# A change to a kernel

A Trainium2 kernel in raw Bass. Each change is traced through the code before it is run; then its result is given, and at the end why.

## The inputs

From the reference program:

~~~python
kernel_name = 'mk_gnn_preln_d1_gnn_r32_bf7e59'
~~~

The reference program's inputs, by name, type and shape:

~~~text
x: float32 [3125, 128]
src: int32 [103125]
dst: int32 [103125]
L0_gnn_Wq: float32 [2, 128, 128]
L0_gnn_bq: float32 [2, 128]
L0_gnn_Wk: float32 [2, 128, 128]
L0_gnn_bk: float32 [2, 128]
L0_gnn_Wv: float32 [2, 128, 128]
L0_gnn_bv: float32 [2, 128]
L0_gnn_Wo: float32 [2, 128, 128]
L0_gnn_bo: float32 [2, 128]
L0_gnn_Wpos: float32 [2, 128, 128]
L0_gnn_bpos: float32 [2, 128]
L0_gnn_Wdeg: float32 [2, 1, 128]
L0_gnn_bdeg: float32 [2, 128]
L0_gnn_ln1_g: float32 [2, 128]
L0_gnn_ln1_b: float32 [2, 128]
L0_gnn_ln2_g: float32 [2, 128]
L0_gnn_ln2_b: float32 [2, 128]
L0_gnn_W1: float32 [2, 128, 512]
L0_gnn_b1: float32 [2, 512]
L0_gnn_W2: float32 [2, 512, 128]
L0_gnn_b2: float32 [2, 128]
~~~

## The kernel

This version passes the check below. Parts that the changes do not touch are left out, as marked.

~~~python
from contextlib import ExitStack
import numpy as np
import concourse.bass as bass
from concourse import mybir
F32 = mybir.dt.float32
BF16 = mybir.dt.bfloat16
I32 = mybir.dt.int32
U32 = mybir.dt.uint32
U8 = mybir.dt.uint8
ALU = mybir.AluOpType
ACT = mybir.ActivationFunctionType
AX = mybir.AxisListType.X
ENG = mybir.EngineType
P = 128
N, D, H, L, FF = 3125, 128, 8, 2, 512
# ... lines 16 to 18 left out
NP = BLOCKS * P
TAIL = N - (BLOCKS - 1) * P
TILES = -(-E // P)
G = 4
# ... lines 23 to 26 left out
SEAM_GROUPS = SEAMS // G
MAIN_GROUPS = -(-(TILES - SEAMS) // G)
GROUPS = SEAM_GROUPS + MAIN_GROUPS
MAIN = MAIN_GROUPS * G
TILES_P = SEAMS + MAIN
HOTS = 2 * SEAM_GROUPS + MAIN_GROUPS
ROW_END, ROW_BEGIN, ROW_MAIN = 0, 32, 32 + SEAMS
SC = -(-(ROW_MAIN + MAIN) // P)
# ... lines 35 to 43 left out
KV = 2 * D
AGG = D + H
LO = 64
HI = NP // LO
# ... lines 48 to 50 left out
CHUNKS = [(sum(CHUNK_SIZES[:c]), size) for c, size in enumerate(CHUNK_SIZES)]
NCH = len(CHUNKS)
CB = max(CHUNK_SIZES)
def ready(c):
    last = CHUNKS[c][0] + CHUNKS[c][1]
    return GROUPS if last == BLOCKS else SEAM_GROUPS - (-(last * (MAIN - 2) // RANKED) // G)
# ... lines 57 to 74 left out
KV_EARLY = 4
KV_ORDER = [k for i in range(KV_EARLY) for k in (i, KV_EARLY + i)] + list(range(2 * KV_EARLY, len(KV_PAIRS)))
HALVES = [(0, 12), (12, BLOCKS)]
ROW_GROUPS = [24 + 17 * i for i in range(11)]
ROWS_A_SLOT = 8
ROW_SLOTS = -(-P // ROWS_A_SLOT)
ROW_TILE = G - 1
ROW_PARTS = 4
# ... lines 83 to 105 left out
def gathers(n):
    return min(G, TILES - n % GROUPS * G)
PICK_GROUPS = [36 + 27 * i for i in range(7)]
PICKS = 2
PICK_AHEAD = BLOCKS + 3
def by_pick(n):
    return n % GROUPS in PICK_GROUPS
def pick_turn(n):
    l, g = step_of(n)
    return l * len(PICK_GROUPS) + PICK_GROUPS.index(g)
def pick_at(n):
    l, g = step_of(n)
    for i, to in enumerate(PICK_GROUPS):
        if 0 <= g - (to - PICK_AHEAD) < BLOCKS:
            return l * len(PICK_GROUPS) + i, g - (to - PICK_AHEAD)
    return None, None
def pick_group(k):
    l, i = divmod(k, len(PICK_GROUPS))
    return l * GROUPS + PICK_GROUPS[i]
def by_rows(n):
    return n % GROUPS in ROW_GROUPS
def pool_gathers(n):
    return gathers(n) - by_rows(n) - PICKS * by_pick(n)
def row_turn(n):
    l, g = step_of(n)
    return l * len(ROW_GROUPS) + ROW_GROUPS.index(g)
def is_seam(n):
    return n % GROUPS < SEAM_GROUPS
def row_of(n, at_begin=False):
    g = n % GROUPS
    if g < SEAM_GROUPS:
        return (ROW_BEGIN if at_begin else ROW_END) + g * G
    return ROW_MAIN + (g - SEAM_GROUPS) * G
# ... lines 139 to 141 left out
def group_of(m):
    l, h = divmod(m, HOTS)
    return l * GROUPS + (h // 2 if h < 2 * SEAM_GROUPS else h - SEAM_GROUPS)
def sums(n):
    return G + 1 if is_seam(n) else gathers(n)
# ... lines 147 to 152 left out
def turn_numbers():
# ... lines 154 to 175 left out
    for phase in range(1, L + 1):
        for s in range(SLOTS):
            for c in range(NCH):
# ... lines 179 to 191 left out
                if phase < L:
                    if at == PE_LN1:
                        use(phase, c, "ln1", a)
                    elif at == PE_QKV and c == NCH - 1:
                        use(phase, c, "p0", 5)
                        use(phase, c, "p1", 7)
                        use(phase, c, "pq", b)
                    elif at == PE_QKV:
                        use(phase, c, "p0", a)
                        use(phase, c, "p1", b)
# ... lines 202 to 205 left out
def build(nc, x_in, src_flat, src_tiles, dst_tiles, dst_last, weights, out):
    with ExitStack() as ctx:
        def sb(name, shape, dt=F32):
            return ctx.enter_context(nc.sbuf_tensor(name, shape, dt))
        def sem(name):
            return ctx.enter_context(nc.semaphore(name))
        bank = [ctx.enter_context(nc.psum_tensor(f"bank{i}", [P, 512], F32)) for i in range(8)]
        kv_table = [nc.dram_tensor(f"kv_table{l}", [NP, KV], F32, kind="Internal").ap() for l in range(L)]
        pick_table = nc.dram_tensor("pick_table", [len(PICK_GROUPS), PICKS * P], F32, kind="Internal").ap()
        rel_table = nc.dram_tensor("rel_table", [SC * P, P], BF16, kind="Internal").ap()
# ... lines 216 to 222 left out
        zeros = sb("zeros", [P, G * H])
# ... lines 224 to 231 left out
        kv_bias = sb("kv_bias", [P, KV])
# ... lines 233 to 241 left out
        loop_kv = sb("loop_kv", [P, 2, CB, KV])
# ... lines 243 to 250 left out
        loop_nan = sb("loop_nan", [P, BLOCKS * H], U8)
        rsum = sb("rsum", [P, BLOCKS, H])
        rel = sb("rel", [P, SC * P])
        srcidx = sb("srcidx", [P, SC * P], U32)
        rankrow = sb("rankrow", [1, SC * P], I32)
        relT = sb("relT", [P, REL_BUFS, BODY, G * P], BF16)
        apart = sb("apart", [P, G * P], BF16)
        kvr = sb("kvr", [P, RING, G, KV])
        kv_rows = sb("kv_rows", [P, 2, KV])
        pick_src = sb("pick_src", [P, PICKS * P])
        pick_kv = sb("pick_kv", [P, 2, KV])
        pick_apart = sb("pick_apart", [P, PICKS * P], BF16)
        pick_hot = sb("pick_hot", [P, 2, PICKS * P])
        minus_node = sb("minus_node", [P, BLOCKS])
        row_src = sb("row_src", [ROW_PARTS, -(-len(ROW_GROUPS) // ROW_PARTS), P], I32)
        onehot = sb("onehot", [P, OH, G, P])
        onehotT = sb("onehotT", [P, OHT, G, P])
        prod = sb("prod", [P, G, D])
        att = sb("att", [P, 2, G * H])
        attc = sb("attc", [P, 2, G * H])
        msg = sb("msg", [P, 2, G, AGG])
# ... lines 272 to 275 left out
        first = sb("first", [P, BLOCKS + 1])
        number = sb("number", [P, BLOCKS])
# ... lines 278 to 284 left out
        after = sb("after", [BLOCKS, 1])
# ... lines 286 to 292 left out
        main_no = sb("main_no", [P, SC])
        permrow = sb("permrow", [1, BLOCKS], I32)
        stepno = sb("stepno", [P, SC])
        steprank = sb("steprank", [P, SC])
        stepblock = sb("stepblock", [P, SC])
        block128 = sb("block128", [P, SC])
        tile_f = sb("tile_f", [P, SC])
        tileno = sb("tileno", [P, SC], U32)
        rankT = sb("rankT", [SC, P], I32)
# ... lines 302 to 308 left out
        ended, inside = (spare[:, P + k * SC * BLOCKS:P + (k + 1) * SC * BLOCKS].rearrange("p (c b) -> p c b", b=BLOCKS) for k in (1, 2))
# ... lines 310 to 314 left out
        xn_nat = spare[:, 0:NP].rearrange("p (b c) -> p b c", c=D)
        spare = loops[:].rearrange("p b c -> p (b c)")
        xnT_nat = spare[:, 0:NP]
        x_raw = spare[:, 0:NP].rearrange("p (b c) -> p b c", c=D)
# ... lines 319 to 321 left out
        spare = spare[:, HE:HE + 2 * SC * P]
        step_dst, step_src = (spare[:, k * SC * P:(k + 1) * SC * P].bitcast(I32) for k in range(2))
        spare = onehotT[:].rearrange("p u j e -> p (u j e)")
        step_dst_f, step_src_f = (spare[:, k * SC * P:(k + 1) * SC * P] for k in range(2))
# ... lines 326 to 332 left out
        rel_bf = prod[:].rearrange("p j d -> p (j d)")[:, 0:SC * P // 2].bitcast(BF16)
# ... lines 334 to 340 left out
        q_nat = qkv[:].rearrange("p u b c -> p u (b c)")[:, :, 0:G * D].rearrange("p u (b c) -> p u b c", c=D)
# ... lines 342 to 364 left out
        s_rows = sem("s_rows")
        s_rows_f = sem("s_rows_f")
# ... lines 367 to 396 left out
        s_zero = sem("s_zero")
        s_q_ranked = [sem(f"s_q_ranked{u}") for u in range(2)]
        s_x_ranked = sem("s_x_ranked")
        s_loop1_kv = [sem(f"s_loop1_kv{u}") for u in range(2)]
        s_loop1_att = sem("s_loop1_att")
        s_loop1_ex = sem("s_loop1_ex")
        s_loop1 = sem("s_loop1")
        s_x0 = sem("s_x0")
        s_looped = sem("s_looped")
        s_x0_added = sem("s_x0_added")
        s_full = [sem(f"s_full{k}") for k in range(8)]
        s_read = [sem(f"s_read{k}") for k in range(8)]
        s_rsum = sem("s_rsum")
        s_norm = sem("s_norm")
        s_var2 = sem("s_var2")
        s_std2 = sem("s_std2")
        s_rstd2 = sem("s_rstd2")
        s_xn2 = sem("s_xn2")
        s_var1 = sem("s_var1")
        s_std1 = sem("s_std1")
        s_rstd1 = sem("s_rstd1")
        s_xn1 = sem("s_xn1")
        s_q = sem("s_q")
        s_table = [sem(f"s_table{u}") for u in range(2)]
        s_loop_att = sem("s_loop_att")
        s_loop_ex = sem("s_loop_ex")
        s_agg0 = sem("s_agg0")
        s_out = sem("s_out")
        s_rel_bf = sem("s_rel_bf")
        s_rel_table = sem("s_rel_table")
# ... lines 427 to 432 stand in the diff
        s_pick_kv = [sem(f"s_pick_kv{u}") for u in range(2)]
        s_pick_apart = sem("s_pick_apart")
        s_pick_hot = sem("s_pick_hot")
        s_picked = sem("s_picked")
        s_pick_kept = sem("s_pick_kept")
        s_kv_rows = [sem(f"s_kv_rows{u}") for u in range(2)]
        s_oh = sem("s_oh")
        s_ohT = sem("s_ohT")
        s_qe = sem("s_qe")
        s_prod = sem("s_prod")
        s_att = sem("s_att")
        s_clip = sem("s_clip")
        s_attc = sem("s_attc")
        s_ex = sem("s_ex")
        s_den = sem("s_den")
        s_msg = sem("s_msg")
        s_agg_ps = sem("s_agg_ps")
        s_agg = sem("s_agg")
        def blocks_of(t, c):
            b0, nb = CHUNKS[c]
            return t[:, b0:b0 + nb, :]
        def bank_blocks(phase, c, what):
            return bank[TURN[phase, c, what][0]][:, 0:CHUNKS[c][1] * D].rearrange("p (b c) -> p b c", c=D)
        def bank_cols(phase, c, what):
            return bank[TURN[phase, c, what][0]][:, 0:CHUNKS[c][1] * P]
        def full(phase, c, what):
            k, before = TURN[phase, c, what]
            return s_full[k], before + 1
        def read(phase, c, what):
            k, before = TURN[phase, c, what]
# ... lines 463 to 468 left out
        def kv_of(b0, nb):
            at = [(first_b, t) for first_b, end_b, t in kv_nat if first_b <= b0 and b0 + nb <= end_b]
            first_b, t = at[0]
            return t[:, (b0 - first_b) * KV:(b0 - first_b + nb) * KV].rearrange("p (b c) -> p b c", c=KV)
# ... lines 473 to 478 left out
        def sum_ps(n, j):
            if is_seam(n):
                return bank[4 + 2 * (n % 2) + j // 3][:, j % 3 * AGG:(j % 3 + 1) * AGG]
            if j == G - 1:
                return bank[5][:, n % 2 * AGG:(n % 2 + 1) * AGG]
            return bank[4 + 2 * (n % 2)][:, j * AGG:(j + 1) * AGG]
        ex = bank[0][:, G * H:2 * G * H]
        iota_ps = bank[0][:, P:2 * P]
        picked = bank[7][:, 0:PICKS * KV]
# ... lines 488 to 490 left out
        perm_ps = bank[0][:, 3 * BLOCKS:4 * BLOCKS]
        deg_ps = bank[0][:, 2 * P:2 * P + BLOCKS]
        degsum_ps = bank[0][:, 3 * P:3 * P + 1]
        def by_block(t, n, size_of=BLOCKS):
            return t.unsqueeze(1).broadcast_to([P, n, size_of])
        def read_block_ranks(engine, b0, nb):
            return nc.values_load_multi_w_load_instructions(blockrank[0:1, b0:b0 + nb], engines=(engine,), min_val=0, max_val=BLOCKS - 1,
                                                            skip_runtime_bounds_check_because="how many blocks have fewer steps")[1]
        def read_ranks(engine, n):
            if is_seam(n):
                return read_block_ranks(engine, n % GROUPS * G, sums(n))
            return nc.values_load_multi_w_load_instructions(rankrow[0:1, row_of(n):row_of(n) + G], engines=(engine,), min_val=0, max_val=BLOCKS - 1,
                                                            skip_runtime_bounds_check_because="a count of the blocks whose steps have ended")[1]
        def read_perm(engine, b0, nb, top=BLOCKS - 1):
            return nc.values_load_multi_w_load_instructions(permrow[0:1, b0:b0 + nb], engines=(engine,), min_val=0, max_val=top,
                                                            skip_runtime_bounds_check_because="the number of the block that has a rank")[1]
        program = ctx.enter_context(nc.Block())
        @program.sync
        def _(sp):
            sp.dma_start(last_i[:], dst_last).then_inc(s_last, 16)
            sp.dma_start(src_nat, src_flat).then_inc(s_src, 16)
            by_block = x_in.rearrange("(b p) c -> p b c", p=P)
            for k in range(X_LOADS):
                blocks = slice(k * X_BLOCKS, (k + 1) * X_BLOCKS)
                sp.dma_start(x_raw[:, blocks, :], by_block[:, blocks, :]).then_inc(s_x[k], 16)
            for l in range(L):
                sp.dma_start(w[l][:], weights[l]).then_inc(s_w[l], 16)
            sp.wait_ge(s_perm, 1)
            sp.wait_ge(s_blockrank, 1)
            sp.wait_ge(*read(0, 0, "rankT"))
            sp.dma_start(rankrow[0:1, :].rearrange("a (c i) -> a c i", i=P), rankT[:].rearrange("c (a i) -> c a i", a=1)).then_inc(s_rankrow, 16)
# ... lines 522 to 532 stand in the diff
            def rel_rows(body):
                if body >= REL_BUFS:
                    sp.wait_ge(s_ohT, (body - REL_BUFS + 1) * BODY)
                group = group_of(body * BODY)
                to = relT[:, body % REL_BUFS, :, :].rearrange("p r c -> p (r c)")
                if is_seam(group):
                    ends = row_of(group) - ROW_END
                    rows_of = rel_table[ROW_END:ROW_END + 2 * (ROW_BEGIN - ROW_END), :].rearrange("(a h s) e -> a h s e", a=1, h=2)
                    sp.dma_start(to.rearrange("p (h c) -> p h c", h=2),
                                 rows_of[:, :, ends:ends + 2 * G, :].rearrange("a h s e -> a h (s e)").broadcast_to([P, 2, 2 * G * P])).then_inc(s_relT[body % REL_BUFS], 16)
                else:
# ... lines 544 to 555 stand in the diff
                if i < KV_EARLY:
                    sp.wait_ge(s_kv_early, i + 1)
                else:
# ... lines 559 to 564 stand in the diff
                for j, r in enumerate(ranks):
                    sp.dma_start(q[:, bass.ds(r, 1), :], q_nat[:, c % 2, j:j + 1, :]).then_inc(s_q_ranked[c % 2], 16)
            sp.wait_ge(s_relu, BLOCKS)
            for b0, nb in NAT:
                for j, r in enumerate(read_block_ranks(ENG.SP, b0, nb)):
                    sp.dma_start(x[:, bass.ds(r, 1), :], x_nat[:, b0 + j:b0 + j + 1, :]).then_inc(s_x_ranked, 16)
            def load_loops(c):
                b0, nb = CHUNKS[c]
                blocks = read_perm(ENG.SP, b0, nb)
                if c == 0:
                    sp.wait_ge(s_first_table, 16 * len(KV_PAIRS))
                elif c >= 2:
                    sp.wait_ge(s_loop1, c - 1)
                table = kv_table[0].rearrange("(b p) c -> p b c", p=P)
                for j, b in enumerate(blocks):
                    sp.dma_start(loop_kv[:, c % 2, j:j + 1, :], table[:, bass.ds(b, 1), :]).then_inc(s_loop1_kv[c % 2], 16)
            def load_x0():
                sp.wait_ge(s_x_ranked, 16 * BLOCKS)
                for b0, nb in NAT:
                    for j, r in enumerate(read_block_ranks(ENG.SP, b0, nb)):
                        sp.dma_start(x0[:, bass.ds(r, 1), :], by_block[:, b0 + j:b0 + j + 1, :]).then_inc(s_x0, 16)
            def store_table(l, c):
                b0, nb = CHUNKS[c]
                blocks = read_perm(ENG.SP, b0, nb)
                table = kv_table[l].rearrange("(b p) c -> p b c", p=P)
                for j, b in enumerate(blocks):
                    sp.wait_ge(*read(l, c, f"p{j}"))
                    sp.dma_start(table[:, bass.ds(b, 1), :], qkv[:, buffer(l, c), j:j + 1, D:3 * D]).then_inc(s_table[buffer(l, c)], 16)
            def store_out(c):
                b0, nb = CHUNKS[c]
                ranks = read_perm(ENG.SP, b0, min(nb, RANKED - b0), RANKED - 1)
                sp.wait_ge(*read(L, c, "y"))
                by_block = out[0:RANKED * P, :].rearrange("(b p) c -> p b c", p=P)
                for j, b in enumerate(ranks):
                    sp.dma_start(by_block[:, bass.ds(b, 1), :], x[:, b0 + j:b0 + j + 1, :]).then_inc(s_out, 16)
                if blocks_by(c) == BLOCKS:
                    sp.dma_start(out[RANKED * P:N, :], x[0:TAIL, RANKED, :]).then_inc(s_out, 16)
            def table_done(l):
                if l == 0:
                    sp.wait_ge(s_first_table, 16 * len(KV_PAIRS))
                else:
                    for u in range(2):
                        c = NCH - 1 - u
                        sp.wait_ge(s_table[buffer(l, c)], stored(l, c))
            def fetch_rows(l, i, part):
                k = l * len(ROW_GROUPS) + i
                if part == 0:
                    if i == 0:
                        table_done(l)
# ... lines 614 to 623 stand in the diff
                        if s < GROUPS and group_of((body - REL_BUFS + 1) * BODY - 1) - 1 == l * GROUPS + s:
                            rel_rows(body)
                    for i, g in enumerate(ROW_GROUPS):
                        part = s - (g - 3 - ROW_SLOTS)
                        if 0 <= part < ROW_SLOTS:
                            fetch_rows(l, i, part)
                    for c, at in parts_at(s, LATE_SP):
                        if l == 0 and s - loop1_slot(c) == SP_LOOP1:
                            load_loops(c)
                        if l + 1 < L and at == SP_TABLE:
                            store_table(l + 1, c)
                        if l + 1 == L and at == SP_OUT:
                            store_out(c)
                if l == 0:
                    load_x0()
            sp.wait_ge(s_out, 16 * BLOCKS)
        @program.gpsimd
        def _(pool):
            def iota(t, pattern, base, per_partition=0):
                pool.iota(t, pattern, base=base, channel_multiplier=per_partition, allow_small_or_imprecise_dtypes=True).then_inc(s_const, 1)
            iota(thr[:], [[P, BLOCKS - 1]], P)
            pool.memset(ones[:], 1.0).then_inc(s_const, 1)
            iota(digit, [[1, LO], [0, 2]], 0)
            iota(pinned[:, 0:RANKED], [[1, RANKED]], 0)
            pool.memset(pinned[:, RANKED:BLOCKS], 1e6).then_inc(s_const, 1)
            pool.memset(first[:, 0:1], -1.0).then_inc(s_const, 1)
            pool.memset(first[:, BLOCKS:BLOCKS + 1], float(TILES_P)).then_inc(s_const, 1)
            pool.memset(ident[:], 0.0).then_inc(s_const, 1)
            iota(plus_p[:], [[0, 1]], 0, 1)
            iota(backward[:], [[-1, BLOCKS]], BLOCKS - 1)
# ... lines 654 to 656 left out
            iota(stepno[:], [[P, SC]], 0, 1)
            iota(main_no[:], [[P, SC]], 0, 1)
            iota(number[:], [[1, BLOCKS]], 0)
# ... lines 660 to 666 left out
            pool.affine_select(out=valid[:], in_=valid[:], compare_op=ALU.is_ge, fill=0.0, base=N - 1, pattern=[[-P, BLOCKS]], channel_multiplier=-1).then_inc(s_const, 1)
            for k, rows_of in enumerate((slice(0, LO), slice(LO, 2 * LO))):
                pool.wait_ge(s_const, CONSTS - 2 + k)
                pool.tensor_copy(halves[rows_of, LO:2 * LO], ident[rows_of, rows_of]).then_inc(s_const, 1)
            pool.wait_ge(s_const, CONSTS)
            def fetch_rows(rows_of, tiles):
                for c in range(SC):
                    pool.indirect_dma_start(rows_of[:, c * P:(c + 1) * P], None, tiles, bass.IndirectOffsetOnAxis(ap=tileno[:, c:c + 1], axis=0)).then_inc(s_rows, 16)
            def split_bias():
                pool.wait_ge(*read(0, 0, "bias"))
                for k in range(PARTS):
                    pool.tensor_copy(bias_bf[:, k, :, :], bias_col[:]).then_inc(s_split, 1)
                    pool.wait_ge(s_split, 2 * k + 1)
                    if k < PARTS - 1:
                        pool.tensor_tensor(bias_col[:], bias_col[:], bias_bf[:, k, :, :], ALU.subtract).then_inc(s_split, 1)
                        pool.wait_ge(s_split, 2 * k + 2)
                pool.tensor_copy(bias_f[:], bias_bf[:].rearrange("p k l c -> p (k l c)")).then_inc(s_split, 1)
            for l in range(L):
                pool.wait_ge(s_w[l], 16)
                pool.tensor_copy(wdeg_wide[:, l, :], w[l][:, V_WDEG:V_WDEG + 1].broadcast_to([P, D])).then_inc(s_wdeg, 1)
            pool.wait_ge(s_tileno, 1)
            fetch_rows(step_dst, dst_tiles)
            fetch_rows(step_src, src_tiles)
            split_bias()
            pool.wait_ge(s_rows, 16 * 2 * SC)
            pool.tensor_copy(step_dst_f, step_dst).then_inc(s_rows_f, 1)
            pool.tensor_copy(step_src_f, step_src).then_inc(s_rows_f, 1)
            pool.wait_ge(s_rows_f, 1)
            pool.wait_ge(s_block128, 1)
            by_step = step_dst_f.rearrange("p (c e) -> p c e", e=P)
# ... lines 697 to 702 stand in the diff
            for k in (2, 3):
                pool.wait_ge(*read(0, k, "rows"))
            for n in range(L * GROUPS):
                l, g = step_of(n)
                if n == 0:
                    pool.wait_ge(s_first_table, 16 * len(KV_PAIRS))
                elif g == 0:
                    for u in range(2):
                        c = NCH - 1 - u
                        pool.wait_ge(s_table[buffer(l, c)], stored(l, c))
                if n >= RING:
                    pool.wait_ge(s_msg, n - RING + 1)
                for j in range(pool_gathers(n)):
                    step = row_of(n, at_begin=True) + j
                    pool.indirect_dma_start(kvr[:, n % RING, j, :], None, kv_table[l], bass.IndirectOffsetOnAxis(ap=srcidx[:, step:step + 1], axis=0)).then_inc(s_kv[n % RING], 16)
        @program.tensor
        def _(pe):
            def claim(phase, c, what):
                k, before = TURN[phase, c, what]
                if before:
                    pe.wait_ge(s_read[k], before)
            def use(phase, c, what):
                return bank[TURN[phase, c, what][0]]
            def bias_row(o, l, r, rows=1, begins=False):
                return pe.matmul(o, ones3[:], bias3[:, l * RC + r:l * RC + r + rows, :].rearrange("k c e -> k (c e)"), start=begins, stop=not begins)
            pe.wait_ge(s_const, COUNT_CONSTS)
            pe.wait_ge(s_count, 1)
            pe.matmul(bank[0][:, 0:BLOCKS - 1], ones[:], count[:], start=True, stop=True).then_inc(s_first_ps, 1)
            def hist_step(k):
                pe.wait_ge(s_hist_oh, k + 1)
# ... lines 733 to 763 left out
            def turn_ranks():
                pe.wait_ge(s_steprank, 1)
                claim(0, 0, "rankT")
                pe.transpose(use(0, 0, "rankT")[0:SC, 0:P], steprank[:], ident[:]).then_inc(full(0, 0, "rankT")[0], 1)
            def turn_rows(k):
                which, half = divmod(k, 2)
                rows_f = (step_dst_f, step_src_f)[which]
                pe.wait_ge(s_rows_f, (3, 2)[which])
                claim(0, k, "rows")
                for c in range(half * 4, min(SC, (half + 1) * 4)):
# ... lines 774 to 782 left out
            def keys_values(i):
# ... lines 784 to 788 left out
                for j in range(nb):
                    o = use(0, i, "kv")[:, j * KV:(j + 1) * KV]
# ... lines 791 to 794 left out
            def spread_bias():
                pe.wait_ge(s_bias3, 16 * PARTS)
                claim(0, 0, "wide")
                pe.matmul(use(0, 0, "wide")[:, 0:KV], ones3[:], bias3[:, R_QKV + 1:R_QKV + 3, :].rearrange("k c e -> k (c e)"), start=True, stop=True).then_inc(full(0, 0, "wide")[0], 1)
# ... lines 799 to 878 left out
            def project_last(phase, c):
                for j in range(CHUNKS[c][1]):
                    claim(phase, c, f"p{j}")
                    o = use(phase, c, f"p{j}")[:, 0:KV]
# ... lines 883 to 947 left out
            def edge_q(n):
                ranks = read_ranks(ENG.PE, n)
# ... lines 950 to 952 left out
                for j in range(gathers(n)):
                    for h, m in enumerate(hots(n)):
                        mm = pe.matmul(bank[2][:, j * D:(j + 1) * D], onehotT[:, m % OHT, j, :],
                                       q[:, bass.ds(ranks[j + h], 1), :].rearrange("p a c -> p (a c)"), start=h == 0, stop=h == len(hots(n)) - 1)
                mm.then_inc(s_qe, 1)
            def edge_sum(n):
# ... lines 959 to 961 left out
                for k in range(sums(n)):
                    of = [(m, k - h) for h, m in enumerate(hots(n)) if 0 <= k - h < G]
                    for m, j in of:
                        mm = pe.matmul(sum_ps(n, k), onehot[:, m % OH, j, :], msg[:, n % 2, j, :], start=(m, j) == of[0], stop=(m, j) == of[-1])
                mm.then_inc(s_agg_ps, 1)
            def pick(k, b):
# ... lines 968 to 970 left out
                if b == 0 and k % len(PICK_GROUPS) == 0:
                    pe.wait_ge(s_agg, sums_by(k // len(PICK_GROUPS) * GROUPS + SEAM_GROUPS))
                pe.wait_ge(s_pick_hot, m + 1)
                pe.wait_ge(s_pick_kv[m % 2], 16 * (m // 2 + 1))
                for j in range(PICKS):
                    mm = pe.matmul(picked[:, j * KV:(j + 1) * KV], pick_hot[:, m % 2, j * P:(j + 1) * P], pick_kv[:, m % 2, :], start=b == 0 and j == 0, stop=b == BLOCKS - 1 and j == PICKS - 1)
# ... lines 977 to 997 left out
        def _(act):
# ... lines 999 to 1037 left out
            def keep_rows(k):
                act.wait_ge(*full(0, k, "rows"))
                cols = slice(k % 2 * 4 * P, min(SC, (k % 2 + 1) * 4) * P)
# ... lines 1041 to 1068 left out
            act.copy(kv_bias[:], bank[TURN[0, 0, "wide"][0]][:, 0:KV]).then_inc(read(0, 0, "wide")[0], 1)
# ... lines 1070 to 1132 left out
            def edge_spread(n):
                for h, m in enumerate(hots(n)):
# ... lines 1135 to 1144 left out
            def pick_hots(k, b):
                m = k * BLOCKS + b
                l, i = divmod(k, len(PICK_GROUPS))
                if m >= 2:
                    act.wait_ge(s_picked, m - 1)
                if i == 0 and b == 0:
                    if l == 0:
                        act.wait_ge(s_first_table, 16 * len(KV_PAIRS))
                    else:
                        for u in range(2):
                            c = NCH - 1 - u
                            act.wait_ge(s_table[buffer(l, c)], stored(l, c))
                act.dma_start(pick_kv[:, m % 2, :], kv_table[l].rearrange("(b p) c -> b p c", p=P)[b, :, :]).then_inc(s_pick_kv[m % 2], 16)
                if b == 0:
                    act.wait_ge(s_pick_src, 16 * (k + 1))
                if m:
                    act.wait_ge(s_pick_hot, m)
                act.activation(pick_apart[:], pick_src[:], ACT.Abs, bias=minus_node[:, b:b + 1]).then_inc(s_pick_apart, 1)
                act.wait_ge(s_pick_apart, m + 1)
                act.activation(pick_hot[:, m % 2, :], pick_apart[:], ACT.Relu, bias=1.0, scale=-1.0).then_inc(s_pick_hot, 1)
                if b == BLOCKS - 1 and k + 1 < L * len(PICK_GROUPS):
                    i = (k + 1) % len(PICK_GROUPS)
                    act.dma_start(pick_src[:], pick_table[i:i + 1, :].broadcast_to([P, PICKS * P])).then_inc(s_pick_src, 16)
            def pick_keep(n):
                k = pick_turn(n)
                act.wait_ge(s_picked, BLOCKS * (k + 1))
                act.wait_ge(s_msg, n - RING + 1)
                act.copy(kvr[:, n % RING, G - PICKS:G, :].rearrange("p j c -> p (j c)"), picked).then_inc(s_pick_kept, 1)
            def edge_exp(n):
                act.wait_ge(s_attc, n + 1)
                t = gathers(n)
                act.activation(ex[:, 0:t * H], attc[:, n % 2, 0:t * H], ACT.Exp).then_inc(s_ex, 1)
                if n >= 2:
                    act.wait_ge(s_agg_ps, n - 1)
                act.activation(msg[:, n % 2, 0:t, D:AGG], attc[:, n % 2, 0:t * H].rearrange("p (j h) -> p j h", h=H), ACT.Exp).then_inc(s_den, 1)
            act.wait_ge(s_pick_table, 16 * PICKS * len(PICK_GROUPS))
            edge_spread(0)
            edge_spread(1)
            for l in range(1, L):
                keep_degree(l)
            for l in range(L):
                for s in range(SLOTS):
                    n = l * GROUPS + s
                    if s < GROUPS:
                        edge_exp(n)
                        if s + 2 < GROUPS:
                            edge_spread(n + 2)
                        k, b = pick_at(n)
                        if k is not None:
                            pick_hots(k, b)
                        if s + 2 < GROUPS and by_pick(n + 2):
                            pick_keep(n + 2)
                    dense_parts(l + 1, s)
                    if l + 1 < L and s - BASE[-1] in ACT_NEXT:
                        edge_spread((l + 1) * GROUPS + ACT_NEXT.index(s - BASE[-1]))
        @program.vector
        def _(dve):
            links = [0]
            def link(instruction):
                links[0] += 1
                instruction.then_inc(s_chain, 1)
                dve.wait_ge(s_chain, links[0])
            def hist_digit(k, oh, values, count_of):
                shape = [P, HP, count_of, 2]
                of_step = values[:, k * HT:(k + 1) * HT].rearrange("p (q e) -> p q e", e=2)
                return dve.tensor_tensor(oh[:, k % 2, :, :, :], digit[:, 0:count_of, :].unsqueeze(1).broadcast_to(shape), of_step.unsqueeze(2).broadcast_to(shape), ALU.is_equal)
            def hist_low(k):
                if k >= 2:
                    dve.wait_ge(s_hist_mm, k - 1)
# ... lines 1214 to 1216 left out
            def scale_and_shift(n, b0, b1):
# ... lines 1218 to 1220 left out
                dve.scalar_tensor_tensor(out=shift[:, b0:b1], in0=mv[:, b0:b1, 0], scalar=-1.0, in1=rstd[:, b0:b1], op0=ALU.mult, op1=ALU.mult).then_inc(s_shift, 1)
            def input_var():
                dve.wait_ge(s_squares_in, BLOCKS)
                dve.wait_ge(s_sums_in, BLOCKS)
                link(dve.tensor_scalar(mv[:, :, 0], x_sums[:, 0, :], 1.0 / D, None, ALU.mult))
                link(dve.tensor_tensor(shift[:], mv[:, :, 0], x_raw[:, :, 0], ALU.subtract))
                link(dve.tensor_tensor(shift[:], shift[:], shift[:], ALU.mult))
                dve.scalar_tensor_tensor(out=mv[:, :, 1], in0=x_sums[:, 1, :], scalar=1.0 / D, in1=shift[:], op0=ALU.mult, op1=ALU.subtract).then_inc(s_var_in, 1)
                dve.wait_ge(s_var_in, 1)
            def first_layer_var(h):
                b0, b1 = HALVES[h]
                dve.wait_ge(s_squares, b1)
                link(dve.tensor_scalar(mv[:, b0:b1, 0], x_sums[:, 0, b0:b1], 1.0 / D, None, ALU.mult))
                link(dve.tensor_tensor(shift[:, b0:b1], mv[:, b0:b1, 0], mv[:, b0:b1, 0], ALU.mult))
                dve.scalar_tensor_tensor(out=mv[:, b0:b1, 1], in0=x_sums[:, 1, b0:b1], scalar=1.0 / D, in1=shift[:, b0:b1], op0=ALU.mult, op1=ALU.subtract).then_inc(s_var0, 1)
                dve.wait_ge(s_var0, h + 1)
            def rank_blocks():
                dve.wait_ge(s_const, STEP_CONSTS)
                dve.wait_ge(s_first_ps, 1)
                link(dve.tensor_copy(first[:, 1:BLOCKS], bank[0][:, 0:BLOCKS - 1]))
                link(dve.scalar_tensor_tensor(out=size[:], in0=first[:, 1:BLOCKS + 1], scalar=-1.0, in1=first[:, 0:BLOCKS], op0=ALU.add, op1=ALU.subtract))
                link(dve.scalar_tensor_tensor(out=key[:], in0=size[:], scalar=32.0, in1=pinned[:], op0=ALU.mult, op1=ALU.add))
                link(dve.tensor_tensor(keydiag[:], key[0:BLOCKS, :], ident[0:BLOCKS, 0:BLOCKS], ALU.mult))
                link(dve.tensor_reduce(keycol[:], keydiag[:], AX, ALU.add))
                link(dve.tensor_scalar(larger[:, 0, :], key[0:BLOCKS, :], keycol[:], None, ALU.is_gt))
                link(dve.tensor_scalar(sizecol[:], keycol[:], plus_p[0:BLOCKS, :], 1.0 / 32, ALU.subtract, ALU.mult))
                dve.tensor_scalar(larger[:, 1, :], larger[:, 0, :], sizecol[:], None, ALU.mult).then_inc(s_sized, 1)
                link(dve.tensor_reduce(after[:], larger[:, 0, :], AX, ALU.add))
                dve.tensor_scalar(placed[:], backward[:], after[:], None, ALU.is_equal).then_inc(s_placed, 1)
            def place_steps():
# ... lines 1251 to 1254 left out
                link(dve.tensor_scalar(begin[:], bank[0][:, 2 * BLOCKS:3 * BLOCKS], float(ROW_MAIN), None, ALU.add))
                link(dve.tensor_tensor(end[:], begin[:], size[:], ALU.add))
                link(dve.scalar_tensor_tensor(out=ahead[:], in0=first[:, 0:BLOCKS], scalar=1.0, in1=begin[:], op0=ALU.add, op1=ALU.subtract))
                dve.wait_ge(s_const, CONSTS)
                dve.tensor_scalar(seam_of[:, 0, :], number[:], plus_p[:], float(-ROW_END), ALU.subtract, ALU.is_equal)
                link(dve.tensor_scalar(seam_of[:, 1, :], number[:], plus_p[:], float(1 - ROW_BEGIN), ALU.subtract, ALU.is_equal))
                dve.tensor_tensor(seam_tile[:, 0, :], seam_of[:, 0, :], first[:, 1:BLOCKS + 1], ALU.mult)
                link(dve.tensor_tensor(seam_tile[:, 1, :], seam_of[:, 1, :], first[:, 0:BLOCKS], ALU.mult))
                link(dve.tensor_tensor(seam_tile[:, 0, :], seam_tile[:, 0, :], seam_tile[:, 1, :], ALU.add))
                link(dve.tensor_tensor(seam_of[:, 0, :], seam_of[:, 0, :], seam_of[:, 1, :], ALU.add))
                steps = stepno[:].unsqueeze(2).broadcast_to([P, SC, BLOCKS])
                link(dve.tensor_tensor(ended, by_block(end[:], SC), steps, ALU.is_le))
                dve.tensor_reduce(steprank[:], ended, AX, ALU.add).then_inc(s_steprank, 1)
                link(dve.tensor_tensor(inside, by_block(begin[:], SC), steps, ALU.is_le))
                link(dve.tensor_tensor(inside, inside, ended, ALU.subtract))
                dve.wait_ge(s_steprank, 1)
                link(dve.tensor_tensor(ended, inside, by_block(ahead[:], SC), ALU.mult))
# ... lines 1272 to 1275 left out
                dve.tensor_scalar(tileno[:], tile_f[:], float(TILES_P - 1), None, ALU.min).then_inc(s_tileno, 1)
                link(dve.tensor_tensor(inside, inside, by_block(number[:], SC), ALU.mult))
                dve.tensor_reduce(stepblock[:], inside, AX, ALU.add).then_inc(s_stepblock, 1)
                dve.wait_ge(s_stepblock, 1)
                dve.tensor_scalar(block128[:], stepblock[:], float(P), None, ALU.mult).then_inc(s_block128, 1)
            def scale_queries():
                for l in range(L):
                    dve.wait_ge(s_w[l], 16)
                    dve.tensor_tensor(pos_bias[:, l:l + 1], w[l][:, V_POS:V_POS + 1], w[l][:, V_DEG:V_DEG + 1], ALU.add).then_inc(s_pos_bias, 1)
                    dve.tensor_scalar(w[l][:, W_QKV:W_QKV + D], w[l][:, W_QKV:W_QKV + D], HD ** -0.5, None, ALU.mult).then_inc(s_wq, 1)
                    link(dve.tensor_copy(bias_col[:, l, :], w[l][:, V_ROWS:V_ROWS + RC]))
                    link(dve.tensor_scalar(bias_col[:, l, R_QKV:R_QKV + 1], bias_col[:, l, R_QKV:R_QKV + 1], HD ** -0.5, None, ALU.mult))
# ... lines 1288 to 1297 left out
            link(dve.tensor_tensor(below, last_f[:].unsqueeze(1).broadcast_to([P, BLOCKS - 1, TC]), thr[:].unsqueeze(2).broadcast_to([P, BLOCKS - 1, TC]), ALU.is_lt))
# ... lines 1299 to 1305 left out
            for k in range(HSTEPS):
# ... lines 1307 to 1327 left out
                elif k == 12:
                    dve.wait_ge(*full(0, 0, "rankT"))
                    dve.tensor_copy(rankT[:], bank[TURN[0, 0, "rankT"][0]][0:SC, 0:P]).then_inc(read(0, 0, "rankT")[0], 1)
            def keep_early(i):
# ... lines 1332 to 1334 left out
                dve.tensor_tensor(kv_of(b0, nb), bank[k][:, 0:nb * KV].rearrange("p (b c) -> p b c", c=KV), kv_bias[:].unsqueeze(1).broadcast_to([P, nb, KV]), ALU.add).then_inc(s_read[k], 1)
            def add_degrees(i):
# ... lines 1337 to 1343 left out
                for j in range(nb):
                    of = to[:, j, :] if i < KV_EARLY else bank[k][:, j * KV:(j + 1) * KV]
                    ins = dve.scalar_tensor_tensor(out=to[:, j, :], in0=u_deg[:, 0, D:3 * D], scalar=deg[:, 0, b0 + j:b0 + j + 1], in1=of, op0=ALU.mult, op1=ALU.add)
# ... lines 1347 to 1354 left out
            dve.scalar_tensor_tensor(out=deg[:, 0, :], in0=deg_ps, scalar=1.0 - (E + N) / N, in1=valid[:], op0=ALU.add, op1=ALU.mult).then_inc(s_deg_in, 1)
# ... lines 1356 to 1360 left out
            dve.tensor_scalar(deg[:, 0, :], deg[:, 0, :], degstd[:], None, ALU.mult).then_inc(s_deg, 1)
# ... lines 1362 to 1377 left out
            def normalise(phase, c, s_root, s_inverse, s_done):
# ... lines 1379 to 1383 left out
                for j in range(nb):
                    b = b0 + j
                    dve.tensor_scalar(xn[:, buffer(phase, c), j, :], x[:, b, :], mv[:, b, 0:1], rstd[:, b:b + 1], ALU.subtract, ALU.mult).then_inc(s_done, 1)
                dve.wait_ge(s_done, (phase - 1) * BLOCKS + b0 + nb)
            def attention_norm(phase, c):
# ... lines 1389 to 1397 left out
                dve.tensor_tensor(by_head(xn[:, buffer(phase, c), 0:nb, :]), by_head(blocks_of(agg[:, :, 0:D], c)),
                                  rsum[:, b0:b0 + nb, :].unsqueeze(3).broadcast_to([P, nb, H, HD]), ALU.mult).then_inc(s_norm, 1)
# ... lines 1400 to 1406 left out
            def qkv_out(phase, c, j):
# ... lines 1408 to 1416 left out
                dve.scalar_tensor_tensor(out=qkv[:, buffer(phase, c), j, :], in0=u_deg[:, phase, :], scalar=deg[:, 1, r:r + 1], in1=bank[k][:, 0:3 * D], op0=ALU.mult, op1=ALU.add).then_inc(s_read[k], 1)
            def qkv_out_last(phase, c):
# ... lines 1419 to 1422 left out
                for j in range(nb):
                    k = TURN[phase, c, f"p{j}"][0]
                    dve.wait_ge(*full(phase, c, f"p{j}"))
                    dve.scalar_tensor_tensor(out=qkv[:, buffer(phase, c), j, D:3 * D], in0=u_deg[:, phase, D:3 * D], scalar=deg[:, 1, b0 + j:b0 + j + 1], in1=bank[k][:, 0:KV], op0=ALU.mult, op1=ALU.add).then_inc(s_read[k], 1)
                k = TURN[phase, c, "pq"][0]
                dve.wait_ge(*full(phase, c, "pq"))
                for j in range(nb):
                    ins = dve.scalar_tensor_tensor(out=qkv[:, buffer(phase, c), j, 0:D], in0=u_deg[:, phase, 0:D], scalar=deg[:, 1, b0 + j:b0 + j + 1], in1=bank[k][:, j * D:(j + 1) * D], op0=ALU.mult, op1=ALU.add)
                ins.then_inc(s_read[k], 1)
            def self_scores(queries, keys, b0, nb, s_done):
                cols = slice(b0 * H, (b0 + nb) * H)
                link(dve.tensor_tensor(prod[:, 0:nb, :], queries, keys, ALU.mult))
# ... lines 1435 to 1446 left out
            def loop_values(phase, c):
                b0, nb = CHUNKS[c]
                dve.wait_ge(s_loop_ex, turn_no(phase, c))
                dve.tensor_tensor(by_head(agg[:, b0:b0 + nb, 0:D]), by_head(qkv[:, buffer(phase, c), 0:nb, 2 * D:3 * D]),
                                  agg[:, b0:b0 + nb, D:AGG].unsqueeze(3).broadcast_to([P, nb, H, HD]), ALU.mult).then_inc(s_agg0, 1)
# ... lines 1452 to 1455 left out
            def loop1_values(c):
                b0, nb = CHUNKS[c]
                dve.wait_ge(s_loop1_ex, c + 1)
                dve.tensor_tensor(by_head(loops[:, b0:b0 + nb, 0:D]), by_head(loop_kv[:, c % 2, 0:nb, D:KV]),
                                  loops[:, b0:b0 + nb, D:AGG].unsqueeze(3).broadcast_to([P, nb, H, HD]), ALU.mult).then_inc(s_loop1, 1)
# ... lines 1461 to 1495 left out
            def edge_onehot(n):
                for h, m in enumerate(hots(n)):
                    row = row_of(n, at_begin=h == 1)
                    if m >= OH:
                        dve.wait_ge(s_agg_ps, group_of(m - OH) + 1)
                    dve.tensor_tensor(onehot[:, m % OH, :, :], iota_ps.unsqueeze(1).broadcast_to([P, G, P]),
                                      rel[:, row:row + G].unsqueeze(2).broadcast_to([P, G, P]), ALU.is_equal).then_inc(s_oh, 1)
            def edge_prod(n):
# ... lines 1504 to 1508 left out
                if by_rows(n):
                    k = row_turn(n)
                    dve.wait_ge(s_kv_rows[k % 2], 16 * P * (k // 2 + 1))
                    dve.tensor_tensor(prod[:, t, :], kv_rows[:, k % 2, 0:D], bank[2][:, t * D:(t + 1) * D], ALU.mult)
                dve.tensor_tensor(prod[:, 0:t, :], kvr[:, n % RING, 0:t, 0:D], bank[2][:, 0:t * D].rearrange("p (j c) -> p j c", c=D), ALU.mult).then_inc(s_prod, 1)
# ... lines 1514 to 1521 left out
            def edge_guard(n):
                dve.wait_ge(s_clip, n + 1)
                cols = slice(0, gathers(n) * H)
                dve.scalar_tensor_tensor(out=attc[:, n % 2, cols], in0=att[:, n % 2, cols], scalar=float("-inf"), in1=attc[:, n % 2, cols], op0=ALU.is_ge, op1=ALU.mult).then_inc(s_attc, 1)
            def edge_msg(n):
                dve.wait_ge(s_ex, n + 1)
                t = gathers(n) - by_rows(n)
                if by_rows(n):
                    dve.tensor_tensor(by_head(msg[:, n % 2, t:t + 1, 0:D]), by_head(kv_rows[:, row_turn(n) % 2:row_turn(n) % 2 + 1, D:KV]),
                                      ex[:, t * H:(t + 1) * H].rearrange("p (j h) -> p j h", h=H).unsqueeze(3).broadcast_to([P, 1, H, HD]), ALU.mult)
                dve.tensor_tensor(by_head(msg[:, n % 2, 0:t, 0:D]), by_head(kvr[:, n % RING, 0:t, D:KV]),
                                  ex[:, 0:t * H].rearrange("p (j h) -> p j h", h=H).unsqueeze(3).broadcast_to([P, t, H, HD]), ALU.mult).then_inc(s_msg, 1)
            def edge_add(n, j, ranks):
# ... lines 1535 to 1537 left out
                if not is_seam(n) and sums(n) == G:
                    j = (j - 1) % G
                target = agg[:, bass.ds(ranks[j], 1), :].rearrange("p a c -> p (a c)")
                dve.tensor_tensor(target, target, sum_ps(n, j), ALU.add).then_inc(s_agg, 1)
            def edge_iteration(n):
                g = n % GROUPS
                ranks = read_ranks(ENG.DVE, n - 2) if g >= 2 else None
# ... lines 1545 to 1556 left out
                if g >= 2 and is_seam(n - 2):
                    add(G)
# ... lines 1559 to 1562 left out
            def queries_nat(c):
# ... lines 1564 to 1568 left out
                for j in range(nb):
                    ins = dve.scalar_tensor_tensor(out=q_nat[:, c % 2, j, :], in0=u_deg[:, 0, 0:D], scalar=deg[:, 0, b0 + j:b0 + j + 1], in1=bank[k][:, j * D:(j + 1) * D], op0=ALU.mult, op1=ALU.add)
# ... lines 1571 to 1592 left out
            for l in range(L):
                if l:
                    dve.wait_ge(s_agg0, l * NCH)
                for s in range(SLOTS):
# ... lines 1597 to 1599 left out
                    elif s == GROUPS:
                        edge_msg(n - 1)
                        for k in (n - 2, n - 1):
                            ranks = read_ranks(ENG.DVE, k)
# ... lines 1604 to 1614 left out
def kernel(**inputs):
# ... lines 1616 to 1619 left out
    x_pad = np.concatenate([np.asarray(inputs["x"]), np.zeros((NP - N, D), np.float32)])
    pad = TILES_P * P - E
    src_tiles = np.concatenate([np.asarray(inputs["src"]), np.full(pad, NP - 1, np.int32)]).reshape(TILES_P, P)
    dst_tiles = np.concatenate([np.asarray(inputs["dst"]), np.full(pad, NP, np.int32)]).reshape(TILES_P, P)
    src_flat = np.concatenate([np.asarray(inputs["src"]), np.full(HE * P - E, NP - 1, np.int32)]).reshape(P, HE)
    dst_last = np.full((TC * P,), NP, np.int32)
# ... lines 1626 to 1642 left out
~~~

## The check

Each version is built for the chip and then run in the instruction-level simulator with its race detector on. The run must end, and the outputs must be finite and agree with the reference within bounds. A version can fail by a data race, a semaphore race, a deadlock, NaN or inf, wrong values, a read of memory that it has not written, or a refusal by the build. The simulator fills memory that was never written with NaN and refuses most reads of bytes that still belong to an earlier tile.

## Change 1, to the kernel above

~~~diff
--- before.py
+++ after.py
@@ -427,6 +427,7 @@
         s_relT = [sem(f"s_relT{u}") for u in range(REL_BUFS)]
         s_apart = sem("s_apart")
         s_kv = [sem(f"s_kv{r}") for r in range(RING)]
+        s_row_bytes = sem("s_row_bytes")
         s_row_src = sem("s_row_src")
         s_pick_table = sem("s_pick_table")
         s_pick_src = sem("s_pick_src")
@@ -522,11 +523,6 @@
             sp.wait_ge(*read(0, 0, "biasT"))
             for k in range(PARTS):
                 sp.dma_start(bias3[k:k + 1, :, :], bias_parts[k * L * RC:(k + 1) * L * RC, :].rearrange("c (a e) -> c a e", a=1)).then_inc(s_bias3, 16)
-            sp.wait_ge(s_rows_f, 2)
-            for i, g in enumerate(PICK_GROUPS):
-                for j in range(PICKS):
-                    c, row = divmod(row_of(g, at_begin=True) + G - PICKS + j, P)
-                    sp.dma_start(pick_table[i:i + 1, j * P:(j + 1) * P], step_src_f[row:row + 1, c * P:(c + 1) * P]).then_inc(s_pick_table, 16)
             sp.wait_ge(s_rel_bf, 1)
             sp.dma_start(rel_table.rearrange("(c p) e -> p c e", p=P), rel_bf.rearrange("p (c e) -> p c e", e=P)).then_inc(s_rel_table, 16)
             sp.wait_ge(s_rel_table, 16)
@@ -544,12 +540,6 @@
                     sp.dma_start(to, rel_table[row_of(group):row_of(group) + BODY * G, :].rearrange("(a s) e -> a (s e)", a=1).broadcast_to([P, BODY * G * P])).then_inc(s_relT[body % REL_BUFS], 16)
             for body in range(REL_BUFS):
                 rel_rows(body)
-            sp.wait_ge(s_pick_table, 16 * PICKS * len(PICK_GROUPS))
-            sp.dma_start(pick_src[:], pick_table[0:1, :].broadcast_to([P, PICKS * P])).then_inc(s_pick_src, 16)
-            sp.wait_ge(s_rows, 16 * 2 * SC)
-            for i, g in enumerate(ROW_GROUPS):
-                c, row = divmod(row_of(g, at_begin=True) + ROW_TILE, P)
-                sp.dma_start(row_src[i % ROW_PARTS:i % ROW_PARTS + 1, i // ROW_PARTS, :], step_src[row:row + 1, c * P:(c + 1) * P]).then_inc(s_row_src, 16)
             table = kv_table[0].rearrange("(b p) c -> p b c", p=P)
             for i in KV_ORDER:
                 b0, nb = KV_PAIRS[i]
@@ -559,6 +549,8 @@
                     sp.wait_ge(*read(0, i, "kv"))
                 sp.dma_start(table[:, b0:b0 + nb, :], kv_of(b0, nb)).then_inc(s_first_table, 16)
             sp.wait_ge(s_row_src, 16 * len(ROW_GROUPS))
+            sp.wait_ge(s_pick_table, 16 * PICKS * len(PICK_GROUPS))
+            sp.dma_start(pick_src[:], pick_table[0:1, :].broadcast_to([P, PICKS * P])).then_inc(s_pick_src, 16)
             for c, (b0, nb) in enumerate(NAT):
                 ranks = read_block_ranks(ENG.SP, b0, nb)
                 sp.wait_ge(*read(0, c, "q"))
@@ -614,10 +606,11 @@
                     if k >= 2:
                         sp.wait_ge(s_msg, (k - 2) // len(ROW_GROUPS) * GROUPS + ROW_GROUPS[(k - 2) % len(ROW_GROUPS)] + 1)
                 p0, p1 = part * ROWS_A_SLOT, min(P, (part + 1) * ROWS_A_SLOT)
-                nodes = nc.values_load_multi_w_load_instructions(row_src[i % ROW_PARTS:i % ROW_PARTS + 1, i // ROW_PARTS, p0:p1], engines=(ENG.SP,), min_val=0, max_val=NP - 1,
-                                                                 skip_runtime_bounds_check_because="the number of a node")[1]
+                nodes = nc.values_load_multi_w_load_instructions(row_src[i % ROW_PARTS:i % ROW_PARTS + 1, i // ROW_PARTS, p0:p1], engines=(ENG.SP,), min_val=0, max_val=(NP - 1) * KV * 4,
+                                                                 skip_runtime_bounds_check_because="the first byte of a node's row")[1]
+                table = kv_table[l].rearrange("(a n) c -> a (n c)", a=1).bitcast(U8)
                 for p, node in zip(range(p0, p1), nodes):
-                    sp.dma_start(kv_rows[p:p + 1, k % 2, :], kv_table[l][bass.ds(node, 1), :]).then_inc(s_kv_rows[k % 2], 16)
+                    sp.dma_start(kv_rows[p:p + 1, k % 2, :].bitcast(U8), table[:, bass.ds(node, KV * 4)]).then_inc(s_kv_rows[k % 2], 16)
             for l in range(L):
                 for s in range(SLOTS):
                     for body in range(REL_BUFS, L * BODIES):
@@ -697,6 +690,16 @@
             pool.tensor_tensor(by_step, by_step, block128[:].unsqueeze(2).broadcast_to([P, SC, P]), ALU.subtract).then_inc(s_rows_f, 1)
             pool.wait_ge(s_rows_f, 3)
             pool.tensor_copy(rel_bf, step_dst_f).then_inc(s_rel_bf, 1)
+            for i, g in enumerate(PICK_GROUPS):
+                for j in range(PICKS):
+                    c, row = divmod(row_of(g, at_begin=True) + G - PICKS + j, P)
+                    pool.dma_start(pick_table[i:i + 1, j * P:(j + 1) * P], step_src_f[row:row + 1, c * P:(c + 1) * P]).then_inc(s_pick_table, 16)
+            pool.wait_ge(s_rows_f, 2)
+            pool.tensor_scalar(step_src, step_src_f, float(KV * 4), None, ALU.mult).then_inc(s_row_bytes, 1)
+            pool.wait_ge(s_row_bytes, 1)
+            for i, g in enumerate(ROW_GROUPS):
+                c, row = divmod(row_of(g, at_begin=True) + ROW_TILE, P)
+                pool.dma_start(row_src[i % ROW_PARTS:i % ROW_PARTS + 1, i // ROW_PARTS, :], step_src[row:row + 1, c * P:(c + 1) * P]).then_inc(s_row_src, 16)
             for c in range(NATS):
                 pool.wait_ge(*full(0, c, "T"))
             pool.memset(agg[:], 0.0).then_inc(s_zero, 1)
~~~

### Trace

1. The hunks in order.
   - Hunk 1 adds semaphore `s_row_bytes`.
   - Hunk 2 removes from SP the wait `s_rows_f` 2 and the 14 DMAs `step_src_f` to `pick_table`.
   - Hunk 3 removes from SP the wait on `s_pick_table`, the first `pick_src` load, the wait `s_rows`, and the 11 DMAs `step_src` to `row_src`.
   - Hunk 4 puts the `s_pick_table` wait and the `pick_src` load after SP's `s_row_src` wait.
   - Hunk 5 makes `fetch_rows` treat the loaded value as a byte offset: table and `kv_rows` viewed as U8, slice `bass.ds(node, KV * 4)`.
   - Hunk 6 puts both DMA sets on the pool, with `tensor_scalar` writing `step_src` = `step_src_f` * 1024 between them.

2. Do the pool's pick DMAs read `step_src_f` before it is written? They stand after `pool.wait_ge(s_rows_f, 3)`, and the later `wait_ge(s_rows_f, 2)` comes too late to guard them. The increments of `s_rows_f` are the copy of `step_dst`, the copy of `step_src` and the subtraction into `by_step`, one each. A value of 3 needs all three, so `step_src_f` is complete before the first `pool.dma_start`. The late wait for 2 is merely redundant.

3. Indices of the pick DMAs. `PICK_GROUPS` runs 36, 63, ..., 198. `ROW_MAIN` is 32 + SEAMS, and the formulas for row and column are the same as in the removed code. Source and destination are one row of 128 F32 each, so no cast occurs. The 14 DMAs give 14 * 16 = 224, which is `16 * PICKS * len(PICK_GROUPS)`. Only the pool now increments `s_pick_table`, and both waiters, SP and ACT, ask for the full 224.

4. Who overwrites `step_src_f`, which lies in `onehotT`? `edge_spread` on ACT belongs to that buffer, and ACT has `act.wait_ge(s_pick_table, 16 * PICKS * len(PICK_GROUPS))` before `edge_spread(0)`. But the `tensor_scalar` also reads `step_src_f`, and `s_pick_table` does not count it: the pick DMAs are issued first, and their completion says nothing about the following pool compute instruction. Could ACT write `onehotT` while `tensor_scalar` still reads? ACT's `edge_spread` also needs its `hots(n)` inputs; its lines 1135 to 1144 are left out. What is printed is that `edge_spread` works from `relT`, loaded by `rel_rows` after `s_rel_table`, which follows `s_rel_bf`, and `s_rel_bf` is incremented by the instruction before the pick DMAs. None of those events follows `tensor_scalar` either. This suspicion is followed in the next step.

5. The possible orders behind `edge_spread(0)`. SP passes `s_rel_bf`, stores `rel_table`, loads `relT`; none of this waits for `s_row_bytes`. SP's first event after `tensor_scalar` is `wait_ge(s_row_src, 176)`, since the pool issues the row DMAs only after `s_row_bytes` 1. What follows that on SP is the `pick_src` load and the `q` ranking. ACT's code before `edge_spread(0)` includes `keep_rows`, the `kv_bias` copy and the left-out lines 999 to 1037, 1041 to 1068 and 1070 to 1132. If ACT waits there for something downstream of SP's `q` ranking or the pool's `s_zero` and gathers, the order is closed; otherwise only `s_pick_table` stands. The printed users of `s_zero` are left out. ACT's `s_first_table` wait is in `pick_hots`, after `edge_spread`, and `s_first_table` itself is not behind `s_row_src`: the table stores precede that wait on SP.

6. Is there another guard through the pool's own order? `tensor_scalar` on [P, SC * P] is issued after 14 SWDGE DMAs, whose completions take about 2 us each by the Trainium skill's fixed cost and overlap. The DMAs run asynchronously, so the pool can reach `tensor_scalar` before they land, and the instruction can outlast them or not. No semaphore from `tensor_scalar` other than `s_row_bytes` exists, and only the pool waits on it. A detector that checks happens-before would therefore report a read by Pool against ACT's write of `onehotT`, unless a left-out ACT wait orders them. In the code before the change, the last readers of `step_src_f` were SP's pick DMAs, counted by `s_pick_table`, and PE's `turn_rows`, counted through the "rows" reads. That likely accounts for ACT's explicit `s_pick_table` wait: it was there to cover those readers.

7. Does `edge_spread` really write the same bytes? `onehotT` is [P, OHT, G, P], 512 columns per slot. `step_src_f` takes columns SC * P to 2 * SC * P. Group 198 is a pick group, so row 32 + SEAMS + (198 - SEAM_GROUPS) * 4 + 2 or more must exist; with SEAMS = 24 (ROW_BEGIN 32, 25 blocks) that is above 800, so SC is at least 7, and `rel_bf` inside `prod` (512 columns) caps SC at 8. `step_src_f` thus begins at column 896 or 1024: slots 1 or 2 onward. Group 0 is a seam group with two hots, m = 0 and 1; group 1 has m = 2 and 3. So `edge_spread(0)` and `edge_spread(1)` write slots 0 to 3, columns 0 to 2047, if OHT is 4 or more, and the overlap is real.

8. `step_src` itself. The write follows `s_rows` 16 * 2 * SC and the copy counted in `s_rows_f`. The row DMAs wait `s_row_bytes`. Later writers were ordered behind SP's `s_row_src` wait, which remains. The removed SP wait `s_rows` is implied by `s_rel_bf`, which SP still takes.

9. Values and bounds. Nodes reach NP - 1 = 3199, and 3199 * 1024 = 3275776 is below 2^24, exact in fp32 and then int32. The table view is [1, 3276800] bytes; 3275776 + 1024 = 3276800 ends exactly at the edge. `kv_rows[p:p+1, k % 2, :]` as U8 is [1, 1024], matching. The source dtype equals the destination's, so SP's HWDGE DMA needs no cast.

10. Deadlock. The pool reaches the new DMAs right after `rel_bf`, with waits only on its own work. SP's waits on `s_row_src` and `s_pick_table` depend only on that. `pick_src` is first needed at group 36 - 28 = 8, well after its load. No cycle appears.

11. Weighing. Offsets, counts and waits of the moved DMAs hold. The one open place is `tensor_scalar` reading `step_src_f` in `onehotT`: ACT's printed guard `s_pick_table` counts only DMAs issued before it. An ordering in the left-out ACT lines (for instance a wait that follows the pool's `s_zero` or SP's ranked `q`) would close it, and dense ACT work before the edge loop makes that possible. The printed lines show no such edge, so a data race is a serious possibility, though a pass stays somewhat more likely given how much of ACT's path before `edge_spread` is unseen.

Verdict before the run: it passes the check (chance of passing: 56 in 100).

### Result

The version failed with a data race.

~~~text
RaceCondition: Single-core race (core 0)
WRITE(onehotT) without proper synchronization with prior op READ(onehotT) which is Pool instruction #73, but this WRITE is only synchronized with Pool instructions through #58.
Prior Instruction I-10541 :  PL TensorScalarPtr wait:S[s_rows_f]>=2 out=[dt.int32@q_set+1728:[[3200, 128], [1, 896]]] in=[dt.float32@onehotT_set+896:[[2048, 128], [1, 896]], 1024] op0=AluOpType.mult reverse0=False op1=AluOpType.bypass reverse1=False apply_transpose=False is_tensor_scalar_addr=False is_scalar_tensor_tensor=False is_tensor_tensor_scan=False negate_second_output=False  update:S[s_row_bytes]++1
Current Instruction I-37719 : ACT Activation wait:S[s_apart]>=2 out=[dt.float32@onehotT_set+512:[[2048, 128], [1, 512]]] in=[dt.bfloat16@apart_set:[[512, 128], [1, 512]], 1, -1, 0] func=ActivationFunctionType.Relu  update:S[s_ohT]++1
~~~

## Trying a fix

Step 6 found it: Pool's TensorScalarPtr #73 reads `onehotT` from +896; ACT's Relu writes +512 to +1023, ordered only through Pool #58. `s_row_bytes` counts that read, so ACT must wait for it before `edge_spread(0)`.

~~~diff
--- before.py
+++ after.py
@@ -1182,4 +1182,5 @@
                 act.activation(msg[:, n % 2, 0:t, D:AGG], attc[:, n % 2, 0:t * H].rearrange("p (j h) -> p j h", h=H), ACT.Exp).then_inc(s_den, 1)
             act.wait_ge(s_pick_table, 16 * PICKS * len(PICK_GROUPS))
+            act.wait_ge(s_row_bytes, 1)
             edge_spread(0)
             edge_spread(1)
~~~

`s_row_bytes` rises once, when `tensor_scalar` completes, so every later ACT write of `onehotT` follows its read. The pool needs nothing from ACT between the pick DMAs, already awaited there, and this increment, so no new cycle appears. The count of 1 is exact. What remains is a second fault hidden behind the early stop, chiefly in the byte-offset row fetch; its bounds and sizes hold in step 9, so a pass is likely. Chance of passing: 88 in 100.

The patched version passed the check.

The pass confirms that the missing edge was the fault; the patched version was not run on a chip. The wait cures it: every hunk of the change stays, and only ACT's freedom to begin `edge_spread(0)` before the multiply has ended is given up. Another place would be the pool: the multiply and its `s_row_bytes` wait, moved ahead of the pick DMAs, would let ACT's existing `s_pick_table` wait cover the read.

## Why change 1 failed

The deciding rule comes from the Trainium skill's architecture overview: engines run in parallel and only semaphores order them, so the hazard is real on a chip. A late multiply could read one-hot values in place of node numbers. The reported overlap, columns 896 to 1023, is the first 128 columns of `step_src_f`, which no row DMA takes: the first row DMA, for group 24, takes row 32 + 4 * 24 + 3 = 131, so its `c` is 1. The columns that the row DMAs take lie in slots 2 and 3, which `edge_spread(1)` writes by step 7, and through those wrong rows could be fetched. The pick DMAs' completion latency probably makes the window narrow; damage there was not run.

Before the change, SP's pick DMAs were covered by `s_pick_table`, and PE's `turn_rows` likely by the "rows" waits in ACT's `keep_rows`, whose calls are left out.

The trace in hindsight. Step 11 went wrong, not the search. Steps 4 to 7 had the reader, the missing edge and the overlapping slots. Step 11 then let an ordering "in the left-out ACT lines" outweigh them: "a pass stays somewhat more likely". That edge was assumed. The diff shows every use of the new `s_row_bytes`, and ACT has none. An indirect edge, by way of later increments that follow the multiply, could not be ruled out from the printed lines; the message rules it out. Step 6 had itself linked ACT's explicit `s_pick_table` wait to the old DMA reads; the same reasoning called for a wait on the new read. Its "those readers" should not include `turn_rows`, which the "rows" counts likely cover. Step 4 calls it printed that `edge_spread` works from `relT`, but the body of `edge_spread` is left out; that is inferred from the wait on `s_ohT` in `rel_rows`.

Step 7 left SC at 7 or 8; the message's 896 columns make it 7. The message's row of 2048 gives four slots, as the step supposed. The checks of byte offsets (3275776 + 1024 = 3276800), DMA counts and group 8 recount correctly, and the patched version passes with those lines unchanged.

To carry over. When a change adds a reader to a buffer that another engine later reuses, check that the reusing engine waits on something that follows that reader's completion; a wait counting DMAs issued before the reader does not cover it.
